# A change to a kernel

A Trainium2 kernel in raw Bass. Each change is traced through the code before it is run; then its result is given, and at the end why.

## The inputs

From the reference program:

~~~python
kernel_name = 'mk_xattn_ffn_d1_seqx_r8_cc98d9'
~~~

The reference program's inputs, by name, type and shape:

~~~text
x: float32 [64, 64, 256]
ctx_512: float32 [64, 64, 64]
L0_xattn_Wq: float32 [256, 256]
L0_xattn_Wkv_expand: float32 [512, 64]
L0_xattn_Wout: float32 [256, 256]
L0_ffn_router_w: float32 [64, 256]
L0_ffn_gate_up_proj: float32 [64, 128, 256]
L0_ffn_down_proj: float32 [64, 256, 64]
L0_ffn_shared_gate_w: float32 [64, 256]
L0_ffn_shared_up_w: float32 [64, 256]
L0_ffn_shared_down_w: float32 [256, 64]
L0_ffn_shared_expert_gate_w: float32 [1, 256]
~~~

## The kernel

This version passes the check below. Parts that the changes do not touch are left out, as marked.

~~~python
from contextlib import ExitStack
import concourse.bass as bass
from concourse import mybir
F32 = mybir.dt.float32
BF16 = mybir.dt.bfloat16
I32 = mybir.dt.int32
U32 = mybir.dt.uint32
ALU = mybir.AluOpType
ACT = mybir.ActivationFunctionType
AX = mybir.AxisListType
P = 128
SEQ = 64
D = 256
KC = D // P
L = 64
NH, HD = 16, 16
HP = NH // 2
TOKENS = 64 * SEQ
NB = TOKENS // P
E, I, TOPK = 64, 64, 8
LN_EPS = 1e-5
SCORE_SCALE = HD ** -0.5
PVW = 2 * HD + 2
W8 = I + 1 + I + E
ROW = D + 2
HB = NB // 2
REGION = HB + 1
SPARE = E * REGION
TH = -(-(HB * TOPK + E - 1) // 8) * 8
TILES = 2 * TH
PAIRS = TILES // 2
NP = 4
NS = 8
PAD_FROM, PADS = HB + 6, 8
NOWHERE = 1 << 20
LN_EXP_SET = 6
MASKED = -1e30
REMOVED = -3e38
C_IDENT, C_UPPER, C_CAUSAL, C_EXPERT, C_REGION = 0, P, 2 * P, 2 * P + 4 * SEQ, 2 * P + 4 * SEQ + E
C_WIDTH = C_REGION + E
def build(nc, x, ctxT, wq, wk, wv, wo, w8, sd, wgu, wd, consts, out):
    xf = x.rearrange("b s d -> (b s) d")
    of = out.rearrange("b s d -> (b s) d")
    dispatch = [nc.dram_tensor(f"dispatch{h}", [(SPARE + 1) * P, ROW], F32, kind="Internal").ap() for h in range(2)]
    results = nc.dram_tensor("results", [TOKENS * TOPK, D], F32, kind="Internal").ap()
    with ExitStack() as es:
        def sb(name, shape, dt=F32):
            return es.enter_context(nc.sbuf_tensor(name, shape, dt))
        def sem(name):
            return es.enter_context(nc.semaphore(name))
        ps = es.enter_context(nc.psum_tensor("ps", [P, 8, 512], F32))
        X = sb("X", [P, NB, D])
        WGU = sb("WGU", [P, E, KC, 2 * I])
        WD = sb("WD", [P, E, D])
        H2 = sb("H2", [P, 2 * TOPK * ROW])
        WQ = sb("WQ", [P, KC, D])
        WO = sb("WO", [P, KC, D])
        WE = sb("WE", [P, KC, W8])
        xh = sb("xh", [P, D])
        xhT = sb("xhT", [P, KC, P])
        qT = sb("qT", [P, KC, P])
        kM = sb("kM", [P, 2 * KC, P])
        VBD = sb("VBD", [P, 2, HP, PVW])
        SM = sb("SM", [P, 4, 4, SEQ])
        PT = sb("PT", [P, HP, P])
        attn = sb("attn", [P, HP, 2, HD])
        attnT = sb("attnT", [P, KC, P])
        h2T = sb("h2T", [P, KC, P])
        ident = sb("ident", [P, P])
# ... lines 70 to 78 left out
        msum = sb("msum", [P, E], BF16)
        msum0 = sb("msum0", [P, E], BF16)
        small = sb("small", [P, 408])
        up = WD[L:P].rearrange("p e d -> p (e d)")
        WK = up[:, 0:512].rearrange("p (a m) -> p a m", a=2 * KC)
        WV = up[:, 512:768].rearrange("p (a m) -> p a m", a=2)
        CTX = up[:, 768:1024].rearrange("p (s t) -> p s t", s=2)
        SD = up[:, 1024:1280]
        hsT = up[:, 1280:1408]
        at = [0]
        def cut(n):
            at[0] += n
            return small[:, at[0] - n:at[0]]
        st1, st2 = cut(6), cut(6)
        mv1 = cut(4).rearrange("p (s c) -> p s c", s=2)
        mv2 = cut(2)
        ln1, ln2, rstd1, rstd2, eps = cut(1), cut(1), cut(2), cut(1), cut(1)
        mx, rden = cut(NH), cut(NH)
        top, dtop, ew, idxf, posf = cut(8), cut(8), cut(8), cut(8), cut(8)
        wsum, rsum = cut(1), cut(1)
        idx = cut(8).bitcast(U32)
        posi_ = cut(2 * TOPK).bitcast(I32)
        posi = posi_.rearrange("p (s k) -> p s k", s=2)
        result_at = posi_.rearrange("p (s t) -> p s t", t=2)
        eg, hs = cut(I + 1), cut(I)
        pose, rep = cut(E), cut(E)
        h2x = H2[:, :].rearrange("p (s k c) -> p s k c", s=2, k=TOPK)
        stage = SM[:, :, :, :].rearrange("p a b c -> p (a b c)")
        xt = H2[:, 0:NP * 2 * ROW].rearrange("p (s t c) -> p s t c", s=NP, t=2)
        eo = H2[:, NP * 2 * ROW:NP * 2 * (ROW + D)].rearrange("p (s t c) -> p s t c", s=NP, t=2)
        xTs = PT[:, :, :].rearrange("p (s t k) r -> p s t k r", s=2, t=2)
        smf = SM[:, :, :, :].rearrange("p a b c -> p (a b c)")
        gate = smf[:, 0:4 * I].rearrange("p (s t c) -> p s t c", s=2, t=2)
        hid = smf[:, 4 * I:8 * I].rearrange("p (s t c) -> p s t c", s=2, t=2)
        hTs = smf[0:I, 8 * I:8 * I + 4 * P].rearrange("p (s t r) -> p s t r", s=2, t=2)
# ... lines 114 to 122 left out
            "p (h t) -> p h t", h=2)
        etab = WE[0:1, :, :].rearrange("p a b -> p (a b)")[:, 0:TILES].bitcast(I32)
        rtab = WO[0:1, :, :].rearrange("p a b -> p (a b)")[:, 0:TILES].bitcast(I32)
        res = WGU[:, :, :, :].rearrange("p e k m -> p (e k m)").rearrange("p (s k d) -> p s k d", s=NS, k=TOPK)
        S_ps = ps[:, 0:4, 0:256].rearrange("p r (a t) -> p r a t", a=4)
        k_ps = ps[:, 0, :].rearrange("p (a t) -> p a t", a=2 * KC)
        wo_ps = ps[:, 1, 0:D]
# ... lines 130 to 145 left out
        x_in = [sem("x_in0"), sem("x_in1")]
        ctx_in = [sem("ctx_in0"), sem("ctx_in1")]
        zeroed = sem("zeroed")
        SETUP = 11
        setup = sem("setup")
        places_made = sem("places_made")
        (stats1_done, var1_ready, ln1_done, rstd1_ready, xh_ready, xhT_made, xhT_ready, k_made, k_ready, v_made,
         v_ready, q_made, q_ready, s_made, mx_ready, sm_ready, p_ready, pt_made, pt_ready, pv_made, rden_ready,
         an_ready, attnT_made, attnT_ready, wo_made, x1_ready, stats2_done, var2_ready, ln2_done, rstd2_ready,
         h2_ready, h2c_ready, h2T_made, h2T_ready, g8_made, top_ready, rep_ready, dtop_ready, mask_ready, idx_ready,
         idxf_ready, ew_ready, rsum_ready, w_ready, eg_ready, egp_ready, egr_ready, hsg_ready, hs_ready, pre_made,
         hsT_made, hsT_ready, sd_made, resid_ready, pose_ready, posf_ready, pos_ready, msum_ready, place_ready) = (
            sem(n) for n in (
                "stats1_done var1_ready ln1_done rstd1_ready xh_ready xhT_made xhT_ready k_made k_ready v_made "
                "v_ready q_made q_ready s_made mx_ready sm_ready p_ready pt_made pt_ready pv_made rden_ready "
                "an_ready attnT_made attnT_ready wo_made x1_ready stats2_done var2_ready ln2_done rstd2_ready "
                "h2_ready h2c_ready h2T_made h2T_ready g8_made top_ready rep_ready dtop_ready mask_ready idx_ready "
                "idxf_ready ew_ready rsum_ready w_ready eg_ready egp_ready egr_ready hsg_ready hs_ready pre_made "
                "hsT_made hsT_ready sd_made resid_ready pose_ready posf_ready pos_ready msum_ready place_ready").split())
        dispatched = [sem("dispatched0"), sem("dispatched1")]
        counts_made, tab_step, tab_ready, ends_made, rows_made, tileno_ready = (
# ... lines 167 to 169 left out
            sem(n) for n in "halved half_counts padrow_ready padding_ready".split())
        xt_in = [sem(f"xt_in{s}") for s in range(NP)]
        scattered = [sem(f"scattered{s}") for s in range(NP)]
        result_at_ready = sem("result_at_ready")
        xT_made, xT_ready, gu_made, gate_ready, hid_ready, hT_made, hT_ready, eo_made, eo_ready = (
            sem(n) for n in "xT_made xT_ready gu_made gate_ready hid_ready hT_made hT_ready eo_made eo_ready".split())
        res_in = [sem(f"res_in{s}") for s in range(NS)]
        red_done, out_ready = sem("red_done"), sem("out_ready")
        out_in = [sem("out_in0"), sem("out_in1")]
        block = es.enter_context(nc.Block())
        def steps(eng, step, second=None):
            for i in range(3):
                step(i, i % 2)
# ... lines 183 to 194 left out
        passed = {}
        def apart(eng):
            if eng not in passed:
                passed[eng] = sem(f"passed{len(passed)}")
            eng.sem_inc(passed[eng], 1)
        def early(i, n):
            return isinstance(i, int) and i < n
        def there(i):
            return not isinstance(i, int) or 0 <= i < NB
        def pair_steps(eng, step):
            for m in range(4):
                step(m, m)
            with eng.Fori(4, PAIRS - (4 - 1), 4) as m:
                for u in range(4):
                    step(m + u, u)
            for m in range(PAIRS, PAIRS + 3):
                step(m, m % 4)
        def pair_there(m):
            return not isinstance(m, int) or 0 <= m < PAIRS
        def block_count(i, s):
            return (i - s) * 8 + 16
        def dispatched_count(i, s):
            return (i - s) * (8 * TOPK)
        def slot_count(m, s):
            return (m - s) * (32 // NP) + 32
        @block.sync
        def _(sp):
# ... lines 222 to 232 left out
            def load(i, s):
                load_x(i + 2, s)
                load_context(i, s)
# ... lines 236 to 247 left out
            EPB = E // 8
# ... lines 249 to 275 left out
            rows_of = [sp.alloc_register(f"rows{t}") for t in range(2)]
            def load_pair(h, m, s):
                if not early(m, NP):
                    sp.wait_ge(hid_ready, m - (NP - 1))
                    sp.wait_ge(result_at_ready, m - (NP - 1))
                sp.reg_load(rows_of, rtab[0:1, bass.ds(m * 2, 2)])
                for t in range(2):
                    r = sp.snap(rows_of[t], min_val=0, max_val=SPARE)
                    sp.dma_start(xt[:, s, t, :], tiles_of[h][r]).then_inc(xt_in[s], 16)
            sp.wait_ge(pads_in[0], 16 * E)
            sp.wait_ge(spare_in, 32)
            for s in range(2):
                sp.wait_ge(dispatched[s], NB // 2 * 16 * TOPK)
            sp.wait_ge(padrow_ready, 2)
            sp.wait_ge(tab_ready, 1)
# ... lines 291 to 297 left out
                for s in range(NP):
                    load_pair(0, m + s, s)
            sp.wait_ge(pads_in[1], 16 * E)
            with sp.Fori(PAIRS // 2, PAIRS - (NP - 1), NP) as m:
                for s in range(NP):
                    load_pair(1, m + s, s)
            for s in range(NP):
                sp.wait_ge(scattered[s], 32 * (PAIRS // NP))
            sp.wait_ge(gu_made, PAIRS)
            res_of = results.rearrange("(n p k) d -> n p k d", p=P, k=TOPK)
            for s in range(NS):
                sp.dma_start(res[:, s, :, :], res_of[s]).then_inc(res_in[s], 16)
            with sp.Fori(NS, NB - (NS - 1), NS) as i:
                for s in range(NS):
                    sp.wait_ge(red_done, i + (s + 1 - NS))
                    sp.dma_start(res[:, s, :, :], res_of[i + s]).then_inc(res_in[s], 16)
        @block.tensor
        def _(pe):
            pe.wait_ge(setup, SETUP)
            pe.wait_ge(weights_in, 16 * 6)
            def transpose_xh(i):
# ... lines 319 to 324 left out
            def project_k(i, s):
                if there(i):
                    pe.wait_ge(ctx_in[s], block_count(i, s))
                    for a in range(2 * KC):
                        t = pe.matmul(k_ps[:, a, :], WK[:, a, :], CTX[:, s, :], start=True, stop=True)
                    t.then_inc(k_made, 1)
# ... lines 331 to 339 left out
            def project_q(i):
                if there(i):
                    pe.wait_ge(xhT_ready, i + 1)
                    for c in range(KC):
                        for kc in range(KC):
                            t = pe.matmul(q_ps[:, c, :], WQ[:, kc, c * P:(c + 1) * P], xhT[:, kc, :],
                                          start=(kc == 0), stop=(kc == KC - 1))
                    t.then_inc(q_made, 1)
# ... lines 348 to 367 left out
            def transpose_p(i):
                if there(i):
                    pe.wait_ge(p_ready, i + 1)
                    for h in range(2):
                        if h == 0:
                            pe.wait_ge(attnT_ready, i)
                        elif not (isinstance(i, int) and i < 2):
                            pe.wait_ge(hs_ready, i - 1)
                            pe.wait_ge(idx_ready, i - 1)
                        for j in range(4):
                            r, c = (4 * h + j) // 2, j % 2
                            t = pe.transpose(PT_ps[h][:, j, :], SM[:, r, 2 * c:2 * c + 2, :], ident[:, :])
                        t.then_inc(pt_made, 1)
# ... lines 381 to 391 left out
            def transpose_attn(i):
                if there(i):
                    pe.wait_ge(an_ready, i + 1)
                    for c in range(KC):
                        t = pe.transpose(aT_ps[:, c, :], attn[:, 4 * c:4 * c + 4, :, :], ident[:, :])
                    t.then_inc(attnT_made, 1)
            def project_out(i):
                if there(i):
                    pe.wait_ge(attnT_ready, i + 1)
                    pe.wait_ge(sm_ready, min(i + 2, NB) if isinstance(i, int) else i + 2)
                    for kc in range(KC):
                        t = pe.matmul(wo_ps, attnT[:, kc, :], WO[:, kc, :], start=(kc == 0), stop=(kc == KC - 1))
                    t.then_inc(wo_made, 1)
# ... lines 405 to 417 left out
            def prefix(i):
                if there(i):
                    pe.wait_ge(resid_ready, i)
                    if isinstance(i, int) and i == HB:
                        pe.wait_ge(halved, 2)
                        pe.matmul(cnt_ps, onesb[:, 0:1], msum0[:, :], start=True, stop=True).then_inc(half_counts, 1)
                    pe.wait_ge(mask_ready, i + 1)
                    pe.wait_ge(msum_ready, i)
                    pe.matmul(pre_ps, upperb[:, :], maskb[:, :], start=True, stop=False)
                    pe.matmul(pre_ps, onesb[:, :], msum[:, :], start=False, stop=True).then_inc(pre_made, 1)
                    pe.wait_ge(hs_ready, i + 1)
                    pe.wait_ge(xhT_ready, min(i + 4, NB) if isinstance(i, int) else i + 4)
                    apart(pe)
                    pe.transpose(hsT_ps, hs, ident[:, :]).then_inc(hsT_made, 1)
            def shared_down(i):
                if there(i):
                    pe.wait_ge(hsT_ready, i + 1)
                    pe.wait_ge(pose_ready, i + 1)
                    pe.matmul(sd_ps, hsT, SD, start=True, stop=True).then_inc(sd_made, 1)
            def step(i, s):
                transpose_xh(i)
                project_k(i, s)
                transpose_attn(i - 2)
                prefix(i - 3)
                project_q(i)
                project_out(i - 2)
                transpose_p(i - 1)
                scores(i)
                shared_down(i - 3)
                transpose_h2(i - 2, s)
                times_v(i - 1)
                project_v(i, s)
                shared_and_router(i - 2)
            steps(pe, step)
            pe.wait_ge(msum_ready, NB)
            pe.wait_ge(resid_ready, NB)
            pe.matmul(ps[0:E, 0, 0:1], msum0[:, :], onesb[:, 0:1], start=True, stop=True)
# ... lines 455 to 466 left out
            experts = [[pe.alloc_register(f"expert{g}_{k}") for k in range(4)] for g in range(2)]
            def load_experts(m, u):
                if pair_there(m) and u % 2 == 0:
                    pe.reg_load(experts[u // 2], etab[0:1, bass.ds(m * 2, 4)])
            def expert(u, t):
                return pe.snap(experts[u // 2][u % 2 * 2 + t], min_val=0, max_val=E - 1)
            def transpose_rows(m, u):
                if pair_there(m):
                    pe.wait_ge(xt_in[u], slot_count(m, u))
                    if not early(m, 2):
                        pe.wait_ge(xT_ready, m - 1)
                    for t in range(2):
                        for c in range(KC):
                            n = pe.transpose(ps[:, u % 2, (t * KC + c) * P:(t * KC + c + 1) * P],
                                             xt[:, u, t, c * P:(c + 1) * P], ident[:, :])
                    n.then_inc(xT_made, 1)
            def gate_up(m, u):
                if pair_there(m):
                    pe.wait_ge(xT_ready, m + 1)
                    if not early(m, 2):
                        pe.wait_ge(hid_ready, m - 1)
                    for t in range(2):
                        e = expert(u, t)
                        for kc in range(KC):
                            n = pe.matmul(ps[:, 2 + u % 2, t * 2 * I:(t + 1) * 2 * I], xTs[:, u % 2, t, kc, :],
                                          WGU[:, e, kc, :], start=(kc == 0), stop=(kc == KC - 1))
                    n.then_inc(gu_made, 1)
            def transpose_hidden(m, u):
                if pair_there(m):
                    pe.wait_ge(hid_ready, m + 1)
                    if not early(m, 2):
                        pe.wait_ge(hT_ready, m - 1)
                    apart(pe)
                    for t in range(2):
                        n = pe.transpose(ps[0:I, 4 + u % 2, t * P:(t + 1) * P], hid[:, u % 2, t, :], ident[:, :])
                    n.then_inc(hT_made, 1)
            def down(m, u):
                if pair_there(m):
                    pe.wait_ge(hT_ready, m + 1)
                    if not early(m, 2):
                        pe.wait_ge(eo_ready, m - 1)
                    for t in range(2):
                        n = pe.matmul(ps[:, 6 + u % 2, t * D:(t + 1) * D], hTs[:, u % 2, t, :],
                                      WD[0:I, expert(u, t), :], start=True, stop=True)
                    n.then_inc(eo_made, 1)
            def pair_step(m, u):
                transpose_rows(m, u)
                load_experts(m - 1, (u + 3) % 4)
                gate_up(m - 1, (u + 3) % 4)
                transpose_hidden(m - 2, (u + 2) % 4)
                down(m - 3, (u + 1) % 4)
            pair_steps(pe, pair_step)
        @block.scalar
        def _(act):
            act.add_instruction(mybir.InstLoadActFuncSet(name=nc.get_next_instruction_name(), engine=mybir.EngineType.Activation,
                                                         ins=[], outs=[], act_func_set_id=LN_EXP_SET))
            act.wait_ge(setup, SETUP)
            def gates(i):
                if there(i):
                    act.wait_ge(g8_made, i + 1)
                    act.wait_ge(hs_ready, i)
                    act.activation(eg, g8_ps[:, 0:I + 1], ACT.Exp, scale=-1.0).then_inc(eg_ready, 1)
            def copy_xhT(i):
                if there(i):
                    act.wait_ge(xhT_made, i + 1)
                    act.wait_ge(q_made, i)
                    act.copy(xhT[:, :, :], xT_ps).then_inc(xhT_ready, 1)
            def copy_k(i):
                if there(i):
                    act.wait_ge(k_made, i + 1)
                    act.wait_ge(s_made, i)
                    act.copy(kM[:, :, :], k_ps).then_inc(k_ready, 1)
            def copy_v(i):
                if there(i):
# ... lines 541 to 602 left out
            def step(i, s):
                gates(i - 3)
                copy_xhT(i)
                copy_v(i - 1)
                copy_k(i)
                choice_weights(i - 3)
                copy_attnT(i - 2)
                copy_hsT(i - 3)
                copy_q(i)
                copy_p(i - 1)
                rstd_2(i - 2)
                rstd_1(i + 2, s)
                copy_h2T(i - 2)
                repeat_h2(i - 2, s)
                exponentials(i)
            rstd_1(0, 0)
            rstd_1(1, 1)
            steps(act, step)
            def gate_silu(m, u):
                if pair_there(m):
                    act.wait_ge(gu_made, m + 1)
                    if not early(m, 2):
                        act.wait_ge(hid_ready, m - 1)
                    gu = ps[:, 2 + u % 2, 0:4 * I].rearrange("p (t c) -> p t c", t=2)
                    act.activation(gate[:, u % 2, :, :], gu[:, :, 0:I], ACT.Silu).then_inc(gate_ready, 1)
            def copy_result(m, u):
                if pair_there(m):
                    act.wait_ge(eo_made, m + 1)
                    if not early(m, NP):
                        act.wait_ge(scattered[u], slot_count(m, u) - 32)
                    act.copy(eo[:, u, :, :], ps[:, 6 + u % 2, 0:2 * D].rearrange("p (t c) -> p t c", t=2)).then_inc(
                        eo_ready, 1)
            def pair_step(m, u):
                gate_silu(m - 1, (u + 3) % 4)
                copy_result(m - 3, (u + 1) % 4)
            pair_steps(act, pair_step)
            out_of = of.rearrange("(n p) d -> n p d", p=P)
            with act.Fori(0, NB - (2 - 1), 2) as i:
                for s in range(2):
                    act.wait_ge(out_ready, i + (s + 1))
                    act.dma_start(out_of[i + s], X[:, i + s, :]).then_inc(out_in[s], 16)
            for s in range(2):
                act.wait_ge(out_in[s], 16 * (NB // 2))
        @block.gpsimd
        def _(pool):
            pool.iota(places[:, :], [[1, TOPK]], base=0, channel_multiplier=TOPK).then_inc(places_made, 1)
            pool.wait_ge(setup, SETUP)
            def scatter_rows(i, s, h):
                if there(i):
                    pool.wait_ge(dispatched[s], dispatched_count(i, s))
                    pool.wait_ge(places_made, i + 1)
                    apart(pool)
                    pool.tensor_copy(h2x[:, s, :, D + 1].bitcast(I32), places[:, :]).then_inc(place_ready, 1)
                    pool.wait_ge(place_ready, i + 1)
                    apart(pool)
                    pool.tensor_scalar(places[:, :], places[:, :], float(P * TOPK), None, ALU.add).then_inc(places_made, 1)
                    pool.wait_ge(h2c_ready, i + 1)
                    pool.wait_ge(w_ready, i + 1)
                    pool.wait_ge(pos_ready, i + 1)
                    apart(pool)
                    for k in range(TOPK):
                        pool.indirect_dma_start(dispatch[h], bass.IndirectOffsetOnAxis(posi[:, s, k:k + 1], 0),
                                                h2x[:, s, k, :], None).then_inc(dispatched[s], 16)
            def step_of(h):
                def step(i, s):
                    scatter_rows(i - 3, 1 - s, h)
                return step
            pool.wait_ge(places_made, 1)
            first, second = step_of(0), step_of(1)
            steps(pool, first, second)
            pool.wait_ge(q_made, NB)
            pool.iota(tilei, [[1, TH]], base=0, channel_multiplier=0).then_inc(tileno_ready, 1)
            def copy_places(m, u):
                if pair_there(m):
                    pool.wait_ge(xt_in[u % NP], slot_count(m, u % NP))
                    if not early(m, 2 * NP):
                        pool.wait_ge(scattered[u % NP], slot_count(m, u % NP) - 64)
                    apart(pool)
                    pool.tensor_copy(result_at[:, u, :], xt[:, u % NP, :, D + 1].bitcast(I32)).then_inc(result_at_ready, 1)
            def scatter_results(m, u):
                if pair_there(m):
                    pool.wait_ge(result_at_ready, m + 1)
                    pool.wait_ge(eo_ready, m + 1)
                    apart(pool)
                    for t in range(2):
                        pool.indirect_dma_start(results, bass.IndirectOffsetOnAxis(result_at[:, u, t:t + 1], 0),
                                                eo[:, u % NP, t, :], None, bounds_check=TOKENS * TOPK - 1,
                                                oob_is_err=False).then_inc(scattered[u % NP], 16)
            def pair_step(m, u):
                copy_places(m, u)
                scatter_results(m - 3, (u + 5) % 8)
            for m in range(8):
                pair_step(m, m)
            with pool.Fori(8, PAIRS - (8 - 1), 8) as m:
                for u in range(8):
                    pair_step(m + u, u)
            for m in range(PAIRS, PAIRS + 3):
                pair_step(m, m % 8)
        @block.vector
        def _(dve):
            dve.memset(padding[:, 0:D + 1], 0.0).then_inc(padding_ready, 1)
            dve.memset(padding[:, D + 1:D + 2].bitcast(I32), NOWHERE).then_inc(padding_ready, 1)
            dve.memset(VBD[:, :, :, :], 0.0).then_inc(zeroed, 1)
            dve.memset(eps, LN_EPS).then_inc(setup, 1)
            dve.memset(onesb[:, :], 1.0).then_inc(setup, 1)
            dve.memset(msum[:, :], 0.0).then_inc(setup, 1)
            dve.wait_ge(zeroed, 1)
            dve.memset(VBD[0:SEQ, :, :, 2 * HD:2 * HD + 1], 1.0).then_inc(setup, 1)
            dve.memset(VBD[SEQ:P, :, :, 2 * HD + 1:PVW], 1.0).then_inc(setup, 1)
            dve.wait_ge(consts_in, 16)
            dve.tensor_copy(ident[:, :], stage[:, C_IDENT:C_IDENT + P]).then_inc(setup, 1)
            dve.tensor_copy(identb[:, :], stage[:, C_IDENT:C_IDENT + P]).then_inc(setup, 1)
            dve.tensor_copy(upperb[:, :], stage[:, C_UPPER:C_UPPER + P]).then_inc(setup, 1)
            dve.tensor_copy(causalb[:, :], stage[:, C_CAUSAL:C_CAUSAL + 4 * SEQ]).then_inc(setup, 1)
            dve.tensor_copy(expertno[:, :], stage[:, C_EXPERT:C_EXPERT + E]).then_inc(setup, 1)
            dve.tensor_copy(regionrow[:, :], stage[:, C_REGION:C_REGION + E]).then_inc(setup, 1)
# ... lines 719 to 754 left out
            def route(i):
                if there(i):
# ... lines 757 to 761 left out
                    dve.match_replace(rep, top, lg_ps, REMOVED).then_inc(rep_ready, 1)
                    dve.tensor_scalar(dtop, top, top[:, 0:1], None, ALU.subtract).then_inc(dtop_ready, 1)
                    dve.wait_ge(rep_ready, i + 1)
                    dve.wait_ge(pre_made, i)
                    dve.tensor_tensor(maskb[:, :], rep, lg_ps, ALU.not_equal).then_inc(mask_ready, 1)
                    dve.max_index(idx, top, lg_ps).then_inc(idx_ready, 1)
                    dve.wait_ge(idx_ready, i + 1)
                    dve.tensor_copy(idxf, idx).then_inc(idxf_ready, 1)
            def shared_hidden(i):
                if there(i):
                    dve.wait_ge(eg_ready, i + 1)
                    dve.tensor_scalar(eg, eg, 1.0, None, ALU.add).then_inc(egp_ready, 1)
                    dve.wait_ge(egp_ready, i + 1)
                    dve.reciprocal(eg, eg).then_inc(egr_ready, 1)
                    dve.wait_ge(egr_ready, i + 1)
                    dve.wait_ge(hsT_made, i)
                    dve.scalar_tensor_tensor(hs, eg[:, 0:I], eg[:, I:I + 1], g_ps, ALU.mult,
                                             ALU.mult).then_inc(hsg_ready, 1)
                    dve.wait_ge(hsg_ready, i + 1)
                    dve.tensor_tensor(hs, hs, u_ps, ALU.mult).then_inc(hs_ready, 1)
            def add_attention(i):
                if there(i):
                    dve.wait_ge(wo_made, i + 1)
                    dve.tensor_tensor(X[:, i, :], X[:, i, :], wo_ps, ALU.add).then_inc(x1_ready, 1)
                    dve.wait_ge(x1_ready, i + 1)
                    apart(dve)
# ... lines 788 to 829 left out
            def step(i, s):
                route(i - 3)
                shared_hidden(i - 3)
                weigh(i - 3, 1 - s)
                place(i - 3, 1 - s)
                add_attention(i - 2)
                stats_1(i + 2, s)
                normalise_2(i - 2, s)
                normalise_1(i + 1, 1 - s)
                row_max(i)
                add_shared(i - 3)
                divide(i - 1)
# ... lines 842 to 870 left out
            def copy_rowsT(m, u):
                if pair_there(m):
                    dve.wait_ge(xT_made, m + 1)
                    if not early(m, 2):
                        dve.wait_ge(gu_made, m - 1)
                    dve.tensor_copy(xTs[:, u % 2, :, :, :],
                                    ps[:, u % 2, :].rearrange("p (t k r) -> p t k r", t=2, k=KC)).then_inc(xT_ready, 1)
            def copy_hiddenT(m, u):
                if pair_there(m):
                    dve.wait_ge(hT_made, m + 1)
                    if not early(m, 2):
                        dve.wait_ge(eo_made, m - 1)
                    dve.tensor_copy(hTs[:, u % 2, :, :],
                                    ps[0:I, 4 + u % 2, 0:2 * P].rearrange("p (t r) -> p t r", t=2)).then_inc(hT_ready, 1)
            def hidden(m, u):
                if pair_there(m):
                    dve.wait_ge(gate_ready, m + 1)
                    if not early(m, 2):
                        dve.wait_ge(hT_made, m - 1)
                    for t in range(2):
                        n = dve.scalar_tensor_tensor(hid[:, u % 2, t, :], gate[:, u % 2, t, :], xt[:, u, t, D:D + 1],
                                                     ps[:, 2 + u % 2, (2 * t + 1) * I:(2 * t + 2) * I], ALU.mult,
                                                     ALU.mult)
                    n.then_inc(hid_ready, 1)
            def pair_step(m, u):
                copy_rowsT(m, u)
                hidden(m - 1, (u + 3) % 4)
                copy_hiddenT(m - 2, (u + 2) % 4)
            pair_steps(dve, pair_step)
            total = PT[:, 0:4, :].rearrange("p (s a) b -> p s (a b)", s=2)
            with dve.Fori(0, NB - (NS - 1), NS) as i:
                for s in range(NS):
                    dve.wait_ge(res_in[s], i * 2 + 16)
                    dve.wait_ge(out_ready, i + max(s - 1, 0))
                    dve.tensor_reduce(total[:, s % 2, :], res[:, s, :, :].rearrange("p k d -> p d k"), AX.X,
                                      ALU.add).then_inc(red_done, 1)
                    dve.wait_ge(red_done, i + (s + 1))
                    dve.tensor_tensor(X[:, i + s, :], X[:, i + s, :], total[:, s % 2, :],
                                      ALU.add).then_inc(out_ready, 1)
_OUTS = [((64, 64, 256), 'float32')]
def kernel(**inputs):
# ... lines 912 to 928 left out
    consts[:, C_CAUSAL:C_CAUSAL + 4 * SEQ] = np.tile(np.triu(np.full((SEQ, SEQ), MASKED), 1), (2, 4))
# ... lines 930 to 946 left out
    args = [nc.dram_tensor(n, v.shape, _mybir.dt.from_np(v.dtype), kind="ExternalInput").ap()
            for n, v in arrays.items()]
    for i, (shape, dtype) in enumerate(_OUTS):
        args.append(nc.dram_tensor(f"out_{i}_dram", shape, _mybir.dt.from_np(np.dtype(dtype)), kind="ExternalOutput").ap())
# ... lines 951 to 954 left out
~~~

## The check

Each version is built for the chip and then run in the instruction-level simulator with its race detector on. The run must end, and the outputs must be finite and agree with the reference within bounds. A version can fail by a data race, a semaphore race, a deadlock, NaN or inf, wrong values, a read of memory that it has not written, or a refusal by the build. The simulator fills memory that was never written with NaN and refuses most reads of bytes that still belong to an earlier tile.

## Change 1, to the kernel above

~~~diff
--- before.py
+++ after.py
@@ -30,6 +30,8 @@
 TILES = 2 * TH
 PAIRS = TILES // 2
 NP = 4
+SUM_FROM = PAIRS // 2 + 8
+SUM_TO = SUM_FROM + 4 * HB
 NS = 8
 PAD_FROM, PADS = HB + 6, 8
 NOWHERE = 1 << 20
@@ -56,14 +58,9 @@
         WQ = sb("WQ", [P, KC, D])
         WO = sb("WO", [P, KC, D])
         WE = sb("WE", [P, KC, W8])
-        xh = sb("xh", [P, D])
-        xhT = sb("xhT", [P, KC, P])
-        qT = sb("qT", [P, KC, P])
-        kM = sb("kM", [P, 2 * KC, P])
-        VBD = sb("VBD", [P, 2, HP, PVW])
+        wide = sb("wide", [P, 4 * D + 2 * KC * P + 2 * HP * PVW])
         SM = sb("SM", [P, 4, 4, SEQ])
         PT = sb("PT", [P, HP, P])
-        attn = sb("attn", [P, HP, 2, HD])
         attnT = sb("attnT", [P, KC, P])
         h2T = sb("h2T", [P, KC, P])
         ident = sb("ident", [P, P])
@@ -79,6 +76,16 @@
         msum = sb("msum", [P, E], BF16)
         msum0 = sb("msum0", [P, E], BF16)
         small = sb("small", [P, 408])
+        used = [0]
+        def operand(n):
+            used[0] += n
+            return wide[:, used[0] - n:used[0]]
+        xh = operand(D)
+        xhT = operand(D).rearrange("p (c t) -> p c t", c=KC)
+        qT = operand(D).rearrange("p (c t) -> p c t", c=KC)
+        attn = operand(D).rearrange("p (h a d) -> p h a d", h=HP, a=2)
+        kM = operand(2 * KC * P).rearrange("p (a t) -> p a t", a=2 * KC)
+        VBD = operand(2 * HP * PVW).rearrange("p (b h c) -> p b h c", b=2, h=HP)
         up = WD[L:P].rearrange("p e d -> p (e d)")
         WK = up[:, 0:512].rearrange("p (a m) -> p a m", a=2 * KC)
         WV = up[:, 512:768].rearrange("p (a m) -> p a m", a=2)
@@ -92,7 +99,7 @@
         st1, st2 = cut(6), cut(6)
         mv1 = cut(4).rearrange("p (s c) -> p s c", s=2)
         mv2 = cut(2)
-        ln1, ln2, rstd1, rstd2, eps = cut(1), cut(1), cut(2), cut(1), cut(1)
+        ln1, ln2, rstd1, rstd2, eps, one = cut(1), cut(1), cut(2), cut(1), cut(1), cut(1)
         mx, rden = cut(NH), cut(NH)
         top, dtop, ew, idxf, posf = cut(8), cut(8), cut(8), cut(8), cut(8)
         wsum, rsum = cut(1), cut(1)
@@ -100,6 +107,7 @@
         posi_ = cut(2 * TOPK).bitcast(I32)
         posi = posi_.rearrange("p (s k) -> p s k", s=2)
         result_at = posi_.rearrange("p (s t) -> p s t", t=2)
+        row_weight = cut(2 * TOPK).rearrange("p (s t) -> p s t", t=2)
         eg, hs = cut(I + 1), cut(I)
         pose, rep = cut(E), cut(E)
         h2x = H2[:, :].rearrange("p (s k c) -> p s k c", s=2, k=TOPK)
@@ -123,6 +131,8 @@
             "p (h t) -> p h t", h=2)
         etab = WE[0:1, :, :].rearrange("p a b -> p (a b)")[:, 0:TILES].bitcast(I32)
         rtab = WO[0:1, :, :].rearrange("p a b -> p (a b)")[:, 0:TILES].bitcast(I32)
+        res0 = wide[:, 0:TOPK * D].rearrange("p (h k d) -> p h k d", h=2, k=TOPK)
+        totals = [attnT[:, :, :].rearrange("p a b -> p (a b)"), h2T[:, :, :].rearrange("p a b -> p (a b)")]
         res = WGU[:, :, :, :].rearrange("p e k m -> p (e k m)").rearrange("p (s k d) -> p s k d", s=NS, k=TOPK)
         S_ps = ps[:, 0:4, 0:256].rearrange("p r (a t) -> p r a t", a=4)
         k_ps = ps[:, 0, :].rearrange("p (a t) -> p a t", a=2 * KC)
@@ -146,21 +156,21 @@
         x_in = [sem("x_in0"), sem("x_in1")]
         ctx_in = [sem("ctx_in0"), sem("ctx_in1")]
         zeroed = sem("zeroed")
-        SETUP = 11
+        SETUP = 12
         setup = sem("setup")
         places_made = sem("places_made")
         (stats1_done, var1_ready, ln1_done, rstd1_ready, xh_ready, xhT_made, xhT_ready, k_made, k_ready, v_made,
          v_ready, q_made, q_ready, s_made, mx_ready, sm_ready, p_ready, pt_made, pt_ready, pv_made, rden_ready,
          an_ready, attnT_made, attnT_ready, wo_made, x1_ready, stats2_done, var2_ready, ln2_done, rstd2_ready,
          h2_ready, h2c_ready, h2T_made, h2T_ready, g8_made, top_ready, rep_ready, dtop_ready, mask_ready, idx_ready,
-         idxf_ready, ew_ready, rsum_ready, w_ready, eg_ready, egp_ready, egr_ready, hsg_ready, hs_ready, pre_made,
+         idxf_ready, ew_ready, rsum_ready, w_ready, eg_ready, egl_ready, egs_ready, hsg_ready, hs_ready, pre_made,
          hsT_made, hsT_ready, sd_made, resid_ready, pose_ready, posf_ready, pos_ready, msum_ready, place_ready) = (
             sem(n) for n in (
                 "stats1_done var1_ready ln1_done rstd1_ready xh_ready xhT_made xhT_ready k_made k_ready v_made "
                 "v_ready q_made q_ready s_made mx_ready sm_ready p_ready pt_made pt_ready pv_made rden_ready "
                 "an_ready attnT_made attnT_ready wo_made x1_ready stats2_done var2_ready ln2_done rstd2_ready "
                 "h2_ready h2c_ready h2T_made h2T_ready g8_made top_ready rep_ready dtop_ready mask_ready idx_ready "
-                "idxf_ready ew_ready rsum_ready w_ready eg_ready egp_ready egr_ready hsg_ready hs_ready pre_made "
+                "idxf_ready ew_ready rsum_ready w_ready eg_ready egl_ready egs_ready hsg_ready hs_ready pre_made "
                 "hsT_made hsT_ready sd_made resid_ready pose_ready posf_ready pos_ready msum_ready place_ready").split())
         dispatched = [sem("dispatched0"), sem("dispatched1")]
         counts_made, tab_step, tab_ready, ends_made, rows_made, tileno_ready = (
@@ -170,10 +180,12 @@
             sem(n) for n in "halved half_counts padrow_ready padding_ready".split())
         xt_in = [sem(f"xt_in{s}") for s in range(NP)]
         scattered = [sem(f"scattered{s}") for s in range(NP)]
-        result_at_ready = sem("result_at_ready")
-        xT_made, xT_ready, gu_made, gate_ready, hid_ready, hT_made, hT_ready, eo_made, eo_ready = (
-            sem(n) for n in "xT_made xT_ready gu_made gate_ready hid_ready hT_made hT_ready eo_made eo_ready".split())
+        xT_made, xT_ready, tags_ready, gu_made, gate_ready, hid_ready, hT_made, hT_ready, eo_made, eo_ready = (
+            sem(n) for n in
+            "xT_made xT_ready tags_ready gu_made gate_ready hid_ready hT_made hT_ready eo_made eo_ready".split())
         res_in = [sem(f"res_in{s}") for s in range(NS)]
+        res0_in = [sem("res0_in0"), sem("res0_in1")]
+        quarter_done, quarter_added = sem("quarter_done"), sem("quarter_added")
         red_done, out_ready = sem("red_done"), sem("out_ready")
         out_in = [sem("out_in0"), sem("out_in1")]
         block = es.enter_context(nc.Block())
@@ -201,14 +213,23 @@
             return isinstance(i, int) and i < n
         def there(i):
             return not isinstance(i, int) or 0 <= i < NB
-        def pair_steps(eng, step):
-            for m in range(4):
+        def pair_steps(eng, step, beside=None):
+            def eights(first, last, also):
+                with eng.Fori(first, last - (8 - 1), 8) as m:
+                    for u in range(8):
+                        step(m + u, u)
+                        if also:
+                            also(m, u)
+            for m in range(8):
                 step(m, m)
-            with eng.Fori(4, PAIRS - (4 - 1), 4) as m:
-                for u in range(4):
-                    step(m + u, u)
+            if beside:
+                eights(8, SUM_FROM, None)
+                eights(SUM_FROM, SUM_TO, beside)
+                eights(SUM_TO, PAIRS, None)
+            else:
+                eights(8, PAIRS, None)
             for m in range(PAIRS, PAIRS + 3):
-                step(m, m % 4)
+                step(m, m % 8)
         def pair_there(m):
             return not isinstance(m, int) or 0 <= m < PAIRS
         def block_count(i, s):
@@ -276,8 +297,8 @@
             rows_of = [sp.alloc_register(f"rows{t}") for t in range(2)]
             def load_pair(h, m, s):
                 if not early(m, NP):
-                    sp.wait_ge(hid_ready, m - (NP - 1))
-                    sp.wait_ge(result_at_ready, m - (NP - 1))
+                    sp.wait_ge(xT_made, m - (NP - 1))
+                    sp.wait_ge(tags_ready, m - (NP - 1))
                 sp.reg_load(rows_of, rtab[0:1, bass.ds(m * 2, 2)])
                 for t in range(2):
                     r = sp.snap(rows_of[t], min_val=0, max_val=SPARE)
@@ -298,18 +319,33 @@
                 for s in range(NP):
                     load_pair(0, m + s, s)
             sp.wait_ge(pads_in[1], 16 * E)
-            with sp.Fori(PAIRS // 2, PAIRS - (NP - 1), NP) as m:
+            res_of = results.rearrange("(n p k) d -> n p k d", p=P, k=TOPK)
+            def load_results(m, b, h):
+                if not early(b, 1):
+                    sp.wait_ge(quarter_done, m + (2 * h - 2 - SUM_FROM))
+                sp.dma_start(res0[:, h, :, :], res_of[b][:, :, h * P:(h + 1) * P]).then_inc(res0_in[h], 16)
+            def pairs(m, b=None):
                 for s in range(NP):
                     load_pair(1, m + s, s)
+                    if b is not None and s % 2 == 0:
+                        load_results(m, b, s // 2)
+            with sp.Fori(PAIRS // 2, SUM_FROM - (NP - 1), NP) as m:
+                pairs(m)
+            for s in range(NP):
+                sp.wait_ge(scattered[s], 32 * (PAIRS // 2 // NP))
+            pairs(SUM_FROM, 0)
+            with sp.Fori(SUM_FROM + NP, SUM_TO - (NP - 1), NP) as m:
+                pairs(m, sp.snap((m - SUM_FROM) // NP))
+            with sp.Fori(SUM_TO, PAIRS - (NP - 1), NP) as m:
+                pairs(m)
             for s in range(NP):
                 sp.wait_ge(scattered[s], 32 * (PAIRS // NP))
             sp.wait_ge(gu_made, PAIRS)
-            res_of = results.rearrange("(n p k) d -> n p k d", p=P, k=TOPK)
             for s in range(NS):
-                sp.dma_start(res[:, s, :, :], res_of[s]).then_inc(res_in[s], 16)
-            with sp.Fori(NS, NB - (NS - 1), NS) as i:
+                sp.dma_start(res[:, s, :, :], res_of[HB + s]).then_inc(res_in[s], 16)
+            with sp.Fori(HB + NS, NB - (NS - 1), NS) as i:
                 for s in range(NS):
-                    sp.wait_ge(red_done, i + (s + 1 - NS))
+                    sp.wait_ge(red_done, i + (s + 1 - NS - HB))
                     sp.dma_start(res[:, s, :, :], res_of[i + s]).then_inc(res_in[s], 16)
         @block.tensor
         def _(pe):
@@ -439,8 +475,8 @@
                 project_k(i, s)
                 transpose_attn(i - 2)
                 prefix(i - 3)
+                project_out(i - 2)
                 project_q(i)
-                project_out(i - 2)
                 transpose_p(i - 1)
                 scores(i)
                 shared_down(i - 3)
@@ -467,18 +503,18 @@
             experts = [[pe.alloc_register(f"expert{g}_{k}") for k in range(4)] for g in range(2)]
             def load_experts(m, u):
                 if pair_there(m) and u % 2 == 0:
-                    pe.reg_load(experts[u // 2], etab[0:1, bass.ds(m * 2, 4)])
+                    pe.reg_load(experts[u // 2 % 2], etab[0:1, bass.ds(m * 2, 4)])
             def expert(u, t):
-                return pe.snap(experts[u // 2][u % 2 * 2 + t], min_val=0, max_val=E - 1)
+                return pe.snap(experts[u // 2 % 2][u % 2 * 2 + t], min_val=0, max_val=E - 1)
             def transpose_rows(m, u):
                 if pair_there(m):
-                    pe.wait_ge(xt_in[u], slot_count(m, u))
+                    pe.wait_ge(xt_in[u % NP], slot_count(m, u % NP))
                     if not early(m, 2):
                         pe.wait_ge(xT_ready, m - 1)
                     for t in range(2):
                         for c in range(KC):
                             n = pe.transpose(ps[:, u % 2, (t * KC + c) * P:(t * KC + c + 1) * P],
-                                             xt[:, u, t, c * P:(c + 1) * P], ident[:, :])
+                                             xt[:, u % NP, t, c * P:(c + 1) * P], ident[:, :])
                     n.then_inc(xT_made, 1)
             def gate_up(m, u):
                 if pair_there(m):
@@ -511,10 +547,10 @@
                     n.then_inc(eo_made, 1)
             def pair_step(m, u):
                 transpose_rows(m, u)
-                load_experts(m - 1, (u + 3) % 4)
-                gate_up(m - 1, (u + 3) % 4)
-                transpose_hidden(m - 2, (u + 2) % 4)
-                down(m - 3, (u + 1) % 4)
+                load_experts(m - 1, (u + 7) % 8)
+                gate_up(m - 1, (u + 7) % 8)
+                transpose_hidden(m - 2, (u + 6) % 8)
+                down(m - 3, (u + 5) % 8)
             pair_steps(pe, pair_step)
         @block.scalar
         def _(act):
@@ -526,6 +562,10 @@
                     act.wait_ge(g8_made, i + 1)
                     act.wait_ge(hs_ready, i)
                     act.activation(eg, g8_ps[:, 0:I + 1], ACT.Exp, scale=-1.0).then_inc(eg_ready, 1)
+                    act.wait_ge(eg_ready, i + 1)
+                    act.activation(eg, eg, ACT.Ln, bias=one).then_inc(egl_ready, 1)
+                    act.wait_ge(egl_ready, i + 1)
+                    act.activation(eg, eg, ACT.Exp, scale=-1.0).then_inc(egs_ready, 1)
             def copy_xhT(i):
                 if there(i):
                     act.wait_ge(xhT_made, i + 1)
@@ -625,16 +665,27 @@
                         act.wait_ge(hid_ready, m - 1)
                     gu = ps[:, 2 + u % 2, 0:4 * I].rearrange("p (t c) -> p t c", t=2)
                     act.activation(gate[:, u % 2, :, :], gu[:, :, 0:I], ACT.Silu).then_inc(gate_ready, 1)
-            def copy_result(m, u):
+            def copy_hiddenT(m, u):
+                if pair_there(m):
+                    act.wait_ge(hT_made, m + 1)
+                    if not early(m, 2):
+                        act.wait_ge(eo_made, m - 1)
+                    act.copy(hTs[:, u % 2, :, :],
+                             ps[0:I, 4 + u % 2, 0:2 * P].rearrange("p (t r) -> p t r", t=2)).then_inc(hT_ready, 1)
+            def weigh_result(m, u):
                 if pair_there(m):
                     act.wait_ge(eo_made, m + 1)
+                    act.wait_ge(tags_ready, m + 1)
                     if not early(m, NP):
-                        act.wait_ge(scattered[u], slot_count(m, u) - 32)
-                    act.copy(eo[:, u, :, :], ps[:, 6 + u % 2, 0:2 * D].rearrange("p (t c) -> p t c", t=2)).then_inc(
-                        eo_ready, 1)
+                        act.wait_ge(scattered[u % NP], slot_count(m, u % NP) - 32)
+                    for t in range(2):
+                        n = act.activation(eo[:, u % NP, t, :], ps[:, 6 + u % 2, t * D:(t + 1) * D], ACT.Copy,
+                                           scale=row_weight[:, u, t:t + 1])
+                    n.then_inc(eo_ready, 1)
             def pair_step(m, u):
-                gate_silu(m - 1, (u + 3) % 4)
-                copy_result(m - 3, (u + 1) % 4)
+                gate_silu(m - 1, (u + 7) % 8)
+                copy_hiddenT(m - 2, (u + 6) % 8)
+                weigh_result(m - 3, (u + 5) % 8)
             pair_steps(act, pair_step)
             out_of = of.rearrange("(n p) d -> n p d", p=P)
             with act.Fori(0, NB - (2 - 1), 2) as i:
@@ -672,16 +723,9 @@
             steps(pool, first, second)
             pool.wait_ge(q_made, NB)
             pool.iota(tilei, [[1, TH]], base=0, channel_multiplier=0).then_inc(tileno_ready, 1)
-            def copy_places(m, u):
-                if pair_there(m):
-                    pool.wait_ge(xt_in[u % NP], slot_count(m, u % NP))
-                    if not early(m, 2 * NP):
-                        pool.wait_ge(scattered[u % NP], slot_count(m, u % NP) - 64)
-                    apart(pool)
-                    pool.tensor_copy(result_at[:, u, :], xt[:, u % NP, :, D + 1].bitcast(I32)).then_inc(result_at_ready, 1)
             def scatter_results(m, u):
                 if pair_there(m):
-                    pool.wait_ge(result_at_ready, m + 1)
+                    pool.wait_ge(tags_ready, m + 1)
                     pool.wait_ge(eo_ready, m + 1)
                     apart(pool)
                     for t in range(2):
@@ -689,21 +733,15 @@
                                                 eo[:, u % NP, t, :], None, bounds_check=TOKENS * TOPK - 1,
                                                 oob_is_err=False).then_inc(scattered[u % NP], 16)
             def pair_step(m, u):
-                copy_places(m, u)
                 scatter_results(m - 3, (u + 5) % 8)
-            for m in range(8):
-                pair_step(m, m)
-            with pool.Fori(8, PAIRS - (8 - 1), 8) as m:
-                for u in range(8):
-                    pair_step(m + u, u)
-            for m in range(PAIRS, PAIRS + 3):
-                pair_step(m, m % 8)
+            pair_steps(pool, pair_step)
         @block.vector
         def _(dve):
             dve.memset(padding[:, 0:D + 1], 0.0).then_inc(padding_ready, 1)
             dve.memset(padding[:, D + 1:D + 2].bitcast(I32), NOWHERE).then_inc(padding_ready, 1)
             dve.memset(VBD[:, :, :, :], 0.0).then_inc(zeroed, 1)
             dve.memset(eps, LN_EPS).then_inc(setup, 1)
+            dve.memset(one, 1.0).then_inc(setup, 1)
             dve.memset(onesb[:, :], 1.0).then_inc(setup, 1)
             dve.memset(msum[:, :], 0.0).then_inc(setup, 1)
             dve.wait_ge(zeroed, 1)
@@ -769,11 +807,7 @@
                     dve.tensor_copy(idxf, idx).then_inc(idxf_ready, 1)
             def shared_hidden(i):
                 if there(i):
-                    dve.wait_ge(eg_ready, i + 1)
-                    dve.tensor_scalar(eg, eg, 1.0, None, ALU.add).then_inc(egp_ready, 1)
-                    dve.wait_ge(egp_ready, i + 1)
-                    dve.reciprocal(eg, eg).then_inc(egr_ready, 1)
-                    dve.wait_ge(egr_ready, i + 1)
+                    dve.wait_ge(egs_ready, i + 1)
                     dve.wait_ge(hsT_made, i)
                     dve.scalar_tensor_tensor(hs, eg[:, 0:I], eg[:, I:I + 1], g_ps, ALU.mult,
                                              ALU.mult).then_inc(hsg_ready, 1)
@@ -875,37 +909,47 @@
                         dve.wait_ge(gu_made, m - 1)
                     dve.tensor_copy(xTs[:, u % 2, :, :, :],
                                     ps[:, u % 2, :].rearrange("p (t k r) -> p t k r", t=2, k=KC)).then_inc(xT_ready, 1)
-            def copy_hiddenT(m, u):
-                if pair_there(m):
-                    dve.wait_ge(hT_made, m + 1)
-                    if not early(m, 2):
-                        dve.wait_ge(eo_made, m - 1)
-                    dve.tensor_copy(hTs[:, u % 2, :, :],
-                                    ps[0:I, 4 + u % 2, 0:2 * P].rearrange("p (t r) -> p t r", t=2)).then_inc(hT_ready, 1)
+            def copy_tags(m, u):
+                if pair_there(m):
+                    dve.wait_ge(xt_in[u % NP], slot_count(m, u % NP))
+                    if not early(m, 2 * NP):
+                        dve.wait_ge(scattered[u % NP], slot_count(m, u % NP) - 64)
+                    apart(dve)
+                    dve.tensor_copy(row_weight[:, u, :], xt[:, u % NP, :, D])
+                    dve.tensor_copy(result_at[:, u, :], xt[:, u % NP, :, D + 1].bitcast(I32)).then_inc(tags_ready, 1)
             def hidden(m, u):
                 if pair_there(m):
                     dve.wait_ge(gate_ready, m + 1)
                     if not early(m, 2):
                         dve.wait_ge(hT_made, m - 1)
-                    for t in range(2):
-                        n = dve.scalar_tensor_tensor(hid[:, u % 2, t, :], gate[:, u % 2, t, :], xt[:, u, t, D:D + 1],
-                                                     ps[:, 2 + u % 2, (2 * t + 1) * I:(2 * t + 2) * I], ALU.mult,
-                                                     ALU.mult)
-                    n.then_inc(hid_ready, 1)
+                    gu = ps[:, 2 + u % 2, 0:4 * I].rearrange("p (t c) -> p t c", t=2)
+                    dve.tensor_tensor(hid[:, u % 2, :, :], gate[:, u % 2, :, :], gu[:, :, I:2 * I],
+                                      ALU.mult).then_inc(hid_ready, 1)
             def pair_step(m, u):
                 copy_rowsT(m, u)
-                hidden(m - 1, (u + 3) % 4)
-                copy_hiddenT(m - 2, (u + 2) % 4)
-            pair_steps(dve, pair_step)
-            total = PT[:, 0:4, :].rearrange("p (s a) b -> p s (a b)", s=2)
-            with dve.Fori(0, NB - (NS - 1), NS) as i:
+                copy_tags(m, u)
+                hidden(m - 1, (u + 7) % 8)
+            def sum_quarter(m, u):
+                b = dve.snap((m - SUM_FROM) // 4) + u // 4
+                h, q = u % 4 // 2, u % 2
+                cols = slice((2 * h + q) * (D // 4), (2 * h + q + 1) * (D // 4))
+                if q == 0:
+                    dve.wait_ge(res0_in[h], (m - SUM_FROM) * 4 + (u // 4 + 1) * 16)
+                apart(dve)
+                dve.tensor_reduce(totals[0][:, cols], res0[:, h, :, q * (D // 4):(q + 1) * (D // 4)].rearrange("p k d -> p d k"), AX.X,
+                                  ALU.add).then_inc(quarter_done, 1)
+                dve.wait_ge(quarter_done, m + (u + 1 - SUM_FROM))
+                t = dve.tensor_tensor(X[:, b, cols], X[:, b, cols], totals[0][:, cols], ALU.add)
+                t.then_inc(out_ready if u % 4 == 3 else quarter_added, 1)
+            pair_steps(dve, pair_step, sum_quarter)
+            with dve.Fori(HB, NB - (NS - 1), NS) as i:
                 for s in range(NS):
-                    dve.wait_ge(res_in[s], i * 2 + 16)
+                    dve.wait_ge(res_in[s], (i - HB) * 2 + 16)
                     dve.wait_ge(out_ready, i + max(s - 1, 0))
-                    dve.tensor_reduce(total[:, s % 2, :], res[:, s, :, :].rearrange("p k d -> p d k"), AX.X,
+                    dve.tensor_reduce(totals[s % 2], res[:, s, :, :].rearrange("p k d -> p d k"), AX.X,
                                       ALU.add).then_inc(red_done, 1)
-                    dve.wait_ge(red_done, i + (s + 1))
-                    dve.tensor_tensor(X[:, i + s, :], X[:, i + s, :], total[:, s % 2, :],
+                    dve.wait_ge(red_done, i + (s + 1 - HB))
+                    dve.tensor_tensor(X[:, i + s, :], X[:, i + s, :], totals[s % 2],
                                       ALU.add).then_inc(out_ready, 1)
 _OUTS = [((64, 64, 256), 'float32')]
 def kernel(**inputs):
~~~

### Trace

1. The hunks in order.
- Constants: SUM_FROM and SUM_TO are added. NB = 32, HB = 16, TH = 192, PAIRS = 192, so they are 104 and 168.
- xh, xhT, qT, attn, kM and VBD become cuts of `wide`.
- `one` and `row_weight` are cut from `small`.
- res0 is laid over `wide`; totals are laid over attnT and h2T.
- SETUP becomes 12; egp/egr become egl/egs; result_at_ready becomes tags_ready; res0_in, quarter_done and quarter_added are new.
- pair_steps goes to eight-wide, with `beside`.
- SP: load_pair waits on other semaphores, load_results is new, and the final loops start at HB.
- PE: project_out moves before project_q; indices become u % NP and u // 2 % 2.
- ACT: gates gains Ln and Exp, copy_hiddenT arrives, and weigh_result scales by row_weight.
- Pool loses copy_places. DVE gains copy_tags and sum_quarter, and hidden loses the weight.

2. `wide` is 4*256 + 512 + 2*8*34 = 2080 floats. The cuts are 4*256, 512 and 544, total 2080. res0 takes 8*256 = 2048, so it fits inside.

3. `small`: 12+4+2+7 = 25; mx and rden give 57; five eights give 97; wsum and rsum 99; idx 107; posi_ 123; row_weight 139; eg and hs 268; pose and rep 396. The width is 408. Lines 114 to 122 are left out and could cut more; nothing printed does.

4. Setup count: eps, one, onesb, msum, two VBD ones and six copies make 12. `one` is written by DVE before ACT passes `act.wait_ge(setup, SETUP)`.

5. gates: exp(-z), then Ln with bias 1, then Exp with scale -1, gives 1/(1+exp(-z)), what the add and reciprocal gave. Each stage waits for the one before (`eg_ready`, `egl_ready`), and DVE waits `egs_ready, i + 1`. The next Exp into eg still waits `hs_ready, i`. Set 6 is named as the ln and exp set, and the Trainium skill states that one set holds both.

6. project_out before project_q: does this lose an order or make a cycle? It waits `attnT_ready` i-1 and `sm_ready` i. ACT in step i runs copy_attnT(i - 2) before copy_q(i), so nothing ahead of copy_attnT needs the delayed project_q(i); copy_xhT(i) needs q_made i, from the earlier step. sm_ready i is for block i-1, whose scores are in PE step i-1. The lost wait on xhT_ready ahead of project_out is implied, since copy_xhT(i) precedes copy_attnT(i - 2) on ACT. Could q_ps share bank 1 with wo_ps? Its line is left out; the old order would then have let project_out write beside copy_q's read with no wait on q_ready, so the printed lines speak against it.

7. Loop ranges. Plain engines: 0..7, then 8..191 in 23 trips, then 192..194 with u = m % 8. DVE: 8..103 (12 trips), 104..167 (8), 168..191 (3). SP: m = 96, 100; then 104 alone with b = 0; then 108..164 with b = 1..15; then 168..188. All agree.

8. Slot xt[m % 4]: the readers are now the transposes and copy_tags; hidden no longer reads it. `sp.wait_ge(xT_made, m - (NP - 1))` and the same on tags_ready cover pair m-4. At m = 4 both ask for 1. The row_weight copy carries no increment, but the result_at copy behind it on the same queue does; the skill gives VectorE a strict FIFO, and the old hidden signalled two instructions by the last one in the same way.

9. result_at and row_weight slot u, m = 8: the wait is slot_count(8,0) - 64 = 32, which is pair 0's scatter complete. That scatter followed weigh_result(0) through eo_ready, so both readers are done. The first writes over posi come after xt_in, and SP waited for all of `dispatched` before the printed loads. Places are at most 2^20, so a VectorE int32 copy is exact.

10. ACT step m: gate_silu(m-1), copy_hiddenT(m-2), weigh_result(m-3). PE step m: transpose_rows(m), gate_up(m-1), transpose_hidden(m-2), down(m-3). gate_silu needs gate_up(m-1), which needs xT_ready from DVE step m-1. transpose_hidden(m-2) needs hidden(m-2), DVE step m-1. down(m-3) needs copy_hiddenT(m-3), ACT step m-1. copy_hiddenT(m-2) waits eo_made m-3, which is pair m-4, PE step m-1. DVE hidden(m-1) needs only gate_silu(m-1) of ACT step m. No cycle. The multiply by the weight is linear, so moving it past WD keeps the value. hid takes one PSUM operand, which is legal.

11. Experts: pairs m and m+1 load group u//2%2 at an even pair. In step m, load_experts(m-1) may write one group while down(m-3) uses the other, as their pair numbers differ by two. Closed.

12. First read of results: SP waits scattered[s] >= 32*24 = 768, the count for pairs 0..95, before res_of[0]. Could pair 99's increments fill in for pair 95's? weigh_result(99) first waits scattered[3] >= 768, so no. Half 0 holds blocks 0..15; later scatters write rows of blocks 16..31, so actual rows are disjoint. SP has loaded to pair 103 by then, enough for pool to scatter pair 95.

13. res0 reuse: block b at m = 104 + 4b, half h, waits quarter_done >= 4b + 2h - 2. For b = 1: h = 0 needs 2 and h = 1 needs 4, which are the quarters of that half of block 0. The DVE read waits `(m - SUM_FROM) * 4 + (u // 4 + 1) * 16`; m = 112, u = 4 gives 64, block 3's fourth load. Last: m = 160, u = 4 gives 256, sixteen loads.

14. Deadlock between SP and DVE? load_results(b,1) sits before load_pair(107 + 4b) and needs quarter 4b-1, done after DVE step 103 + 4b, whose pairs are loaded. DVE's quarter 4b+2 at step 106 + 4b needs that load, issued after pair 106 + 4b. It closes.

15. totals[0] columns are rewritten four quarters later. The wait on quarter_done j+1 covers reduce j, behind addition j-1 in the FIFO, so the earlier reading addition is done. attnT, h2T and the cuts of `wide` otherwise belong to the phases ahead of the pairs, which every engine left before pair 95 was scattered.

16. Tail: out_ready is 16 after quarter 63, and the loop from i = 16 waits 16. res_in waits 16 then 32; SP's red_done at i = 24, s = 0 asks for 1. X[:, b] reaches ACT through out_ready, raised on u % 4 == 3 behind the other quarters in order.

17. Weighing: no fault is found. The riskiest new access is res0's load of results beside running scatters, closed by `sp.wait_ge(scattered[s], 32 * (PAIRS // 2 // NP))`. What remains open is left-out lines: cuts of `small`, the bank of q_ps, and how the builder takes `//` on a loop index. The forecast is a pass.

Verdict before the run: it passes the check (chance of passing: 77 in 100).

### Result

The version passed the check.

## Why change 1 passed

A near version deadlocked:

~~~text
DeadlockException: Deadlock detected!
simulate(): machine quiescent with 5 timeline(s) still parked — deadlock:
  Core 0: PE waits for SP, SP waits for DVE, DVE waits for PE.
  The program has branches, so an instruction said to be still to come may never run.
  Core 0: PE is stuck at I-3168 (RegisterAlu, just before kernel.py:513): xt_in0 (Sem184) is 896 and must be >= 928. SP I-1010 (DMACopy, kernel.py:305) adds 16 on each pass of its loop, and SP is stuck in that loop at I-7604; 3 more instructions would add to it.
[cut]
~~~

From that version to this one (the hunks that bear on the fault; 2 others are left out):

~~~diff
--- before.py
+++ after.py
@@ -31,6 +31,5 @@
 PAIRS = TILES // 2
 NP = 4
-RES_FROM = PAIRS // 2 + 8
-SUM_FROM = RES_FROM + 8
+SUM_FROM = PAIRS // 2 + 8
 SUM_TO = SUM_FROM + 4 * HB
 NS = 8
@@ -321,18 +321,21 @@
             sp.wait_ge(pads_in[1], 16 * E)
             res_of = results.rearrange("(n p k) d -> n p k d", p=P, k=TOPK)
-            def pairs(m):
+            def load_results(m, b, h):
+                if not early(b, 1):
+                    sp.wait_ge(quarter_done, m + (2 * h - 2 - SUM_FROM))
+                sp.dma_start(res0[:, h, :, :], res_of[b][:, :, h * P:(h + 1) * P]).then_inc(res0_in[h], 16)
+            def pairs(m, b=None):
                 for s in range(NP):
                     load_pair(1, m + s, s)
-            with sp.Fori(PAIRS // 2, RES_FROM - (NP - 1), NP) as m:
+                    if b is not None and s % 2 == 0:
+                        load_results(m, b, s // 2)
+            with sp.Fori(PAIRS // 2, SUM_FROM - (NP - 1), NP) as m:
                 pairs(m)
             for s in range(NP):
                 sp.wait_ge(scattered[s], 32 * (PAIRS // 2 // NP))
-            pairs(RES_FROM)
-            sp.dma_start(res0, res_of[0]).then_inc(res0_in, 16)
-            with sp.Fori(RES_FROM + NP, RES_FROM + NP * HB - (NP - 1), NP) as m:
-                pairs(m)
-                sp.wait_ge(quarter_done, m - RES_FROM)
-                sp.dma_start(res0, res_of[sp.snap((m - RES_FROM) // NP)]).then_inc(res0_in, 16)
-            with sp.Fori(RES_FROM + NP * HB, PAIRS - (NP - 1), NP) as m:
+            pairs(SUM_FROM, 0)
+            with sp.Fori(SUM_FROM + NP, SUM_TO - (NP - 1), NP) as m:
+                pairs(m, sp.snap((m - SUM_FROM) // NP))
+            with sp.Fori(SUM_TO, PAIRS - (NP - 1), NP) as m:
                 pairs(m)
             for s in range(NP):
@@ -929,9 +932,10 @@
             def sum_quarter(m, u):
                 b = dve.snap((m - SUM_FROM) // 4) + u // 4
-                cols = slice(u % 4 * (D // 4), (u % 4 + 1) * (D // 4))
-                if u % 4 == 0:
-                    dve.wait_ge(res0_in, (m - SUM_FROM) * 4 + (u // 4 + 1) * 16)
+                h, q = u % 4 // 2, u % 2
+                cols = slice((2 * h + q) * (D // 4), (2 * h + q + 1) * (D // 4))
+                if q == 0:
+                    dve.wait_ge(res0_in[h], (m - SUM_FROM) * 4 + (u // 4 + 1) * 16)
                 apart(dve)
-                dve.tensor_reduce(totals[0][:, cols], res0[:, :, cols].rearrange("p k d -> p d k"), AX.X,
+                dve.tensor_reduce(totals[0][:, cols], res0[:, h, :, q * (D // 4):(q + 1) * (D // 4)].rearrange("p k d -> p d k"), AX.X,
                                   ALU.add).then_inc(quarter_done, 1)
                 dve.wait_ge(quarter_done, m + (u + 1 - SUM_FROM))
~~~

The change could most easily have broken where SP both loads pairs and waits on sums that DVE makes while it consumes those pairs.

Quarter j (from 0) is finished in DVE step 104 + j, behind `copy_rowsT` and `copy_tags` of that pair. In `load_results`, `sp.wait_ge(quarter_done, m + (2 * h - 2 - SUM_FROM))` therefore asks for DVE step m + 2h - 3. It stands after `load_pair` of pair m + 2h, so every pair needed has been issued. It also covers both quarters of that half of the previous block, so `res0` is free.

The near version had SUM_FROM 112 and RES_FROM 104. After loading pairs m to m + 3, SP waited on `sp.wait_ge(quarter_done, m - RES_FROM)`. At m = 108 that asks for 4 quarters, made in DVE steps 112 to 115, but pair 112 was not yet loaded.

The message fits: `xt_in0` is 896, which is 28 pairs at 32 each, two loads of 16 (pairs 0, 4, …, 108), and PE needs 928, which is `slot_count(112, 0)`. It names the cycle PE on SP, SP on DVE, DVE on PE. The printed part does not name the wait at which SP is parked, but PE has passed pairs 109 to 111 to reach pair 112, so SP has issued them, and this `quarter_done` wait is the next one in SP's loop.

The rule comes from the code: a wait may need only steps whose pairs were already issued.

On a chip. No chip run of this version is shown, and a pass in the simulator leaves that open.

The trace in hindsight. The forecast was right. Step 14 decided it: it places `load_results(b,1)` before `load_pair(107 + 4b)` and finds its wait needs DVE step 103 + 4b, which the near version's order broke. Step 13 supplies the counts 2 and 4. Step 17 names the `scattered` wait as the riskiest place, while the run that failed broke at step 14's pairing. Step 6 on `q_ps`, step 3 on further cuts of `small`, and step 17 on `//` rested on left-out lines or the builder; the pass settles those for this check only.

To carry over. When a queue that loads a pipeline's inputs gains a wait on a consumer's progress, work out which consumer step meets that count and check that every input up to that step is issued before the wait.
